# A change to a kernel

A Trainium2 kernel in raw Bass. Each change is traced through the code before it is run; then its result is given, and at the end why.

## The kernel

This version passes the check below. Parts that the changes do not touch are left out, as marked.

~~~python
from contextlib import ExitStack
import concourse.bass as bass
from concourse import mybir
F32 = mybir.dt.float32
F32R = mybir.dt.float32r
I32 = mybir.dt.int32
ALU = mybir.AluOpType
ACT = mybir.ActivationFunctionType
AX = mybir.AxisListType
P = 128
BATCH, CH, L = 8, 256, 512
HD = 8
HEADS = CH // HD
LB = L // P
TOK = BATCH * CH
TILES = TOK // P
HT = BATCH * HD
PAIRS = HT * HD
EXPERTS = 8
HID = L * 4 // 3
NC = -(-HID // P)
TB = TOK // 512
TOPK = 2
ST = 256
STEPS = (TOK * TOPK + EXPERTS * (ST - 1)) // ST
SLOTS = STEPS * ST
BLOCKS = 3 * NC
HC = NC // 2
TURNED = EXPERTS * NC
KROW = P + L
EPS = 1e-5
def positive(value):
    return not isinstance(value, int) or value > 0
def rows_of(c):
# ... lines 35 to 46 stand in the diff
    place = {"at": base}
    def sb(name, shape, dt=F32, at=None):
        size = 4
        for n in shape[1:]:
            size *= n
        if at is None:
            at = place["at"]
            place["at"] = at + (size + 31) // 32 * 32
        return nc.alloc_sbuf_tensor_at(name, shape, dt, offset=at)
    acc = sb("acc", [P, TILES, L])
    x_hi = sb("x_hi", [P, LB, TOK], F32R)
    x_lo = sb("x_lo", [P, LB, TOK], F32R)
    stage = place["at"]
# ... lines 60 to 63 left out
    w2_hi = sb("w2_hi", [P, NC, L], F32R)
    w2_lo = sb("w2_lo", [P, NC, L], F32R)
# ... lines 66 to 69 left out
    stage_end = place["at"]
    w_raw = sb("w_raw", [P, 2, 3 * L])
    router_area = place["at"]
    tokens_raw = sb("tokens_raw", [P, 2, ST // P, L])
    router_end = place["at"]
    x_hi_at = stage - 2 * LB * TOK * 4
    row_bytes = TOK * 4
    step_hi = [sb(f"step_hi{i}", [P, LB, ST], F32R, at=x_hi_at + 2 * i * row_bytes) for i in range(2)]
# ... lines 78 to 84 stand in the diff
    moments = sb("moments", [P, 2, 2])
    var_eps = sb("var_eps", [P, 2])
    minus_mean = sb("minus_mean", [P, 2])
# ... lines 88 to 94 left out
    wr_rows_at = place["at"]
    picked = sb("picked", [P, TILES, EXPERTS])
    slot = sb("slot", [P, TILES, EXPERTS])
    upto = [sb(f"upto{i}", [P, TILES, EXPERTS]) for i in range(2)]
# ... lines 99 to 107 stand in the diff
    table_end = 229368
    place["at"] = stage
    x_raw = sb("x_raw", [P, 2, L])
    c_raw = sb("c_raw", [P, 2, L])
    c_rev = sb("c_rev", [P, L])
    xn = sb("xn", [P, 2, L])
    yn = sb("yn", [P, L])
    qT = sb("qT", [P, 2, LB, P])
    cT = sb("cT", [P, 2, LB, P])
    t_raw = sb("t_raw", [P, 2, L])
    t_hi = sb("t_hi", [P, 2, L], F32R)
    t_lo = sb("t_lo", [P, 2, L], F32R)
# ... lines 120 to 124 left out
    turned = sb("turned", [P, 2, 3 * L])
    w1_nat = sb("w1_nat", [P, 2, L])
    w3_nat = sb("w3_nat", [P, 2, L])
    w2_nat = sb("w2_nat", [P, 2, LB, P])
    assert place["at"] <= router_end, (place["at"], router_end)
# ... lines 130 to 136 stand in the diff
    larger = sb("larger", [P, TILES, EXPERTS, EXPERTS])
    equal = sb("equal", [P, TILES, EXPERTS, EXPERTS])
    assert place["at"] <= router_end
    place["at"] = table_area
    before = sb("before", [P, EXPERTS, EXPERTS])
    earlier = sb("earlier", [P, P])
    ones = sb("ones", [P, P])
    limits = sb("limits", [P, TOK // ST])
    step_no = sb("step_no", [P, STEPS])
    per_expert = sb("per_expert", [P, 2, EXPERTS])
    pairs8 = sb("pairs8", [P, EXPERTS, EXPERTS])
    assert place["at"] <= table_end, (place["at"], table_end)
# ... lines 149 to 154 stand in the diff
        banks = [stack.enter_context(nc.psum_tensor(f"bank{i}", [P, 512], F32)) for i in range(8)]
        conv_ps = banks[0:4]
        q_ps, c_ps, y_ps, turn_ps = banks[4], banks[5], banks[6], banks[7]
        out_ps, u_ps, v_ps, w_ps = banks[0:4], banks[4], banks[5], banks[6:8]
        wr_ps, router_ps = banks[6], banks[7]
        zeroed = sem("zeroed"); ident_ready = sem("ident_ready"); kern_in = sem("kern_in")
        kern_skip = sem("kern_skip"); kpad_written = sem("kpad_written")
        x_in = [sem(f"x_in{i}") for i in range(2)]
        c_in = [sem(f"c_in{i}") for i in range(2)]
        t_in = [sem(f"t_in{i}") for i in range(2)]
        ln_steps = sem("ln_steps"); rstd_ready = sem("rstd_ready"); shift_ready = sem("shift_ready")
        c_reversed = sem("c_reversed"); xn_ready = sem("xn_ready")
        q_turned = sem("q_turned"); c_turned = sem("c_turned")
        qT_ready = sem("qT_ready"); cT_ready = sem("cT_ready")
        t_hi_ready = sem("t_hi_ready"); t_lo_ready = sem("t_lo_ready")
        kv_ready = sem("kv_ready"); kv_hi_ready = sem("kv_hi_ready"); kv_lo_ready = sem("kv_lo_ready")
        conv_done = sem("conv_done"); scaled_ready = sem("scaled_ready"); attn_ready = sem("attn_ready")
        attn_turned = sem("attn_turned"); acc_written = sem("acc_written"); yn_ready = sem("yn_ready")
        yn_turned = sem("yn_turned"); x_hi_ready = sem("x_hi_ready"); x_lo_ready = sem("x_lo_ready")
        yn_stored = sem("yn_stored")
        wr_in = sem("wr_in"); wr_turned = sem("wr_turned"); wr_hi_ready = sem("wr_hi_ready")
        wr_lo_ready = sem("wr_lo_ready"); logits_done = sem("logits_done")
# ... lines 177 to 185 stand in the diff
        turned_copied = sem("turned_copied")
        turned_stored = [sem(f"turned_stored{i}") for i in range(2)]
        tokens_turned = sem("tokens_turned"); tokens_hi_ready = sem("tokens_hi_ready")
        tokens_lo_ready = sem("tokens_lo_ready")
        w_turned = sem("w_turned"); w_hi_ready = sem("w_hi_ready"); w_lo_ready = sem("w_lo_ready")
        u_done = sem("u_done"); v_done = sem("v_done"); silu_ready = sem("silu_ready")
        hidden_ready = sem("hidden_ready")
# ... lines 193 to 200 stand in the diff
        def split3(hi_a, lo_a, hi_b, lo_b):
# ... lines 202 to 207 stand in the diff
            return (k + 1, TOKENS_AFTER.index(c - 1), 1 - p) if c - 1 in TOKENS_AFTER else None
        def weight_block(c, m, src, w1, w3, w2):
            rows = rows_of(c)
# ... lines 211 to 219 left out
        def _(sp):
            sp.dma_start(krows[:, P:KROW], ssm_kernel).then_inc(kern_in, 16)
            sp.dma_start(d_col[:, :], d_skip.rearrange("(h o) -> h o", o=1)).then_inc(kern_in, 16)
            def load_tile(t, p):
                if not (isinstance(t, int) and t < 2):
                    used = sp.to_reg(t - 1)
                    sp.wait_ge(xn_ready, used)
                    sp.wait_ge(c_reversed, used)
                for s in range(2):
                    sp.dma_start(acc[s * HT:(s + 1) * HT, bass.ds(t, 1), :].rearrange("p o l -> p (o l)"),
                                 x_heads[bass.ds(t, 1), s, :, :, :].rearrange("o b j l -> (o b) j l")
                                 ).then_inc(x_in[p], 16)
                    for raw, heads, landed in ((x_raw, x_heads, x_in), (c_raw, c_heads, c_in)):
                        sp.dma_start(raw[s * HT:(s + 1) * HT, p, :],
                                     heads[bass.ds(t, 1), s, :, :, :].rearrange("o b j l -> (o b) j l")
                                     ).then_inc(landed[p], 16)
            def load_table(t, s):
                if not (isinstance(t, int) and t < 1):
                    used = sp.to_reg(2 * t + s - 1)
                    sp.wait_ge(t_lo_ready, used)
                sp.dma_start(t_raw[:, s, :],
                             bass.AP(kpad.tensor, t * (2 * KROW) + (s * KROW + 1), [[1, P], [1, L]])
                             ).then_inc(t_in[s], 16)
            def load_nat(q, e, c):
                w1, w3, w2 = (sw1, sw3, sw2) if e is None else (
                    w[bass.ds(e, 1), :, :].rearrange("o r c -> (o r) c") for w in (ew1, ew3, ew2))
                rows, slot_no = rows_of(c), c % 2
                if not (isinstance(q, int) and q < 2):
                    used = 3 * q - 3
                    sp.wait_ge(w_turned, used if isinstance(q, int) else sp.to_reg(used))
# ... lines 250 to 254 left out
            def store_turned(q, c):
                done = 3 * q + 3
                sp.wait_ge(turned_copied, done if isinstance(q, int) else sp.to_reg(done))
                sp.dma_start(turned_dram[bass.ds(q, 1), :, :].rearrange("o p l -> (o p) l"),
                             turned[:, c % 2, :]).then_inc(turned_stored[c % 2], 16)
            def store_yn(t):
                done = t + 1 if isinstance(t, int) else sp.to_reg(t + 1)
                sp.wait_ge(yn_ready, done)
                sp.dma_start(yn_dram.rearrange("(t p) l -> t p l", p=P)[bass.ds(t, 1), :, :
# ... lines 264 to 271 left out
            load_table(0, 0)
            load_table(0, 1)
            load_nat(0, 0, 0)
# ... lines 275 to 282 stand in the diff
                store = [(NC * e + HC * p + (i - 2 * HC), (HC * p + i) % NC) for i in range(HC)]
                tiles = not (isinstance(t, int) and t >= TILES)
                def load_chunk_ahead(i):
                    q, expert, c = load[i]
                    shared = isinstance(q, int) and q >= TURNED
# ... lines 288 to 304 left out
            with sp.Fori(2, TILES // 2) as half:
                for p in range(2):
                    ahead(2 * half + p, p, half)
            sp.dma_start(wr_rows[:, :], wr).then_inc(wr_in, 16)
            ahead(TILES, 0, EXPERTS)
            ahead(TILES + 1, 1, EXPERTS)
# ... lines 311 to 320 stand in the diff
                sp.dma_start(results[bass.ds(step, 1), :, :, :].rearrange("o p i l -> (o p) i l"),
                             result[:, slot_no, :, :]).then_inc(result_stored[slot_no], 16)
            def load_step(step, back):
                expert = sp.value_load(expert_of_step[0:1, bass.ds(step, 1)], min_val=0, max_val=EXPERTS - 1)
                for c in range(NC):
                    split = BLOCKS * step + (BLOCKS + 3 * c - 3)
                    sp.wait_ge(w_lo_ready, split if isinstance(step, int) else sp.to_reg(split))
                    sp.dma_start(w_raw[:, c % 2, :],
                                 turned_dram.rearrange("(e c) p l -> e c p l", c=NC)[bass.ds(expert, 1), c, :, :
                                                                                    ].rearrange("o p l -> (o p) l")
# ... lines 331 to 361 stand in the diff
            nc.gpsimd.memset(before[:, :, :], 1.0).then_inc(masks_filled, 1)
            nc.gpsimd.memset(earlier[:, :], 1.0).then_inc(masks_filled, 1)
            nc.gpsimd.memset(ones[:, :], 1.0).then_inc(masks_ready, 1)
            pool.wait_ge(masks_filled, 2)
            nc.gpsimd.affine_select(out=before[:, :, :], in_=before[:, :, :], compare_op=ALU.is_gt, fill=0.0,
                                    base=0, pattern=[[1, EXPERTS], [-1, EXPERTS]], channel_multiplier=0
                                    ).then_inc(masks_ready, 1)
            nc.gpsimd.affine_select(out=earlier[:, :], in_=earlier[:, :], compare_op=ALU.is_gt, fill=0.0,
                                    base=0, pattern=[[1, P]], channel_multiplier=-1).then_inc(masks_ready, 1)
            nc.gpsimd.iota(limits[:, :], [[ST, TOK // ST]], base=0, channel_multiplier=0,
# ... lines 372 to 379 stand in the diff
                                        ).then_inc(rstd_ready, 1)
                pool.wait_ge(rstd_ready, n)
                nc.gpsimd.tensor_tensor(shift[:, k:k + 1], minus_mean[:, k:k + 1], rstd[:, k:k + 1], ALU.mult
# ... lines 383 to 389 left out
            def product(g, s, p, k, tile):
# ... lines 391 to 395 left out
                one = cT[:, p, k, s * HT:(s + 1) * HT].rearrange("p (b j) -> p b j", j=HD)
                nc.gpsimd.tensor_tensor(kv[:, k % 2, :].rearrange("p (b j i) -> p b j i", j=HD, i=HD),
                                        one.unsqueeze(3).broadcast_to([P, BATCH, HD, HD]),
                                        one.unsqueeze(2).broadcast_to([P, BATCH, HD, HD]),
                                        ALU.mult).then_inc(kv_ready, 1)
# ... lines 401 to 425 left out
            with pool.Fori(1, TILES // 2 - 1) as half:
                step(2 * half, 0)
                step(2 * half + 1, 1)
# ... lines 429 to 465 stand in the diff
                for i in range(ST // P):
                    pool.indirect_dma_start(tokens_raw[:, p, i, :], None, yn_dram,
                                            bass.IndirectOffsetOnAxis(ids_now[:, p, i:i + 1], 0)
                                            ).then_inc(tokens_in[p], 16)
            gather_tokens(0, 0, 0)
            gather_tokens(1, 1, 0)
            with pool.Fori(1, STEPS // 2) as half:
# ... lines 473 to 487 stand in the diff
                act.wait_ge(c_in[p], use)
                if not (isinstance(t, int) and t < 1):
                    act.wait_ge(c_turned, t)
                nc.scalar.activation(c_rev[:, :], c_raw[:, p, ::-1], ACT.Copy).then_inc(c_reversed, 1)
            def normalise_x(t, p, n):
# ... lines 493 to 495 left out
                nc.scalar.activation(xn[:, p, :], x_raw[:, p, :], ACT.Identity, bias=shift[:, 0:1],
                                     scale=rstd[:, 0:1]).then_inc(xn_ready, 1)
            def round_table(g, s, use):
# ... lines 499 to 501 left out
                nc.scalar.activation(t_hi[:, s, :], t_raw[:, s, :], ACT.Copy).then_inc(t_hi_ready, 1)
            def copy_turned(h, p, j):
                i, m = j // 3, j % 3
                n = (BLOCKS * h) + (BLOCKS // 2 * p + j)
                act.wait_ge(w_turned, n + 1)
                if m == 0 and not (isinstance(h, int) and NC * h + HC * p + i < 2):
                    act.wait_ge(turned_stored[(HC * p + i) % 2], 16 * (HC * h) + 16 * ((HC * p + i) // 2))
                nc.scalar.activation(turned[:, (HC * p + i) % 2, m * L:(m + 1) * L], turn_ps[:, :], ACT.Copy
                                     ).then_inc(turned_copied, 1)
            def round_product(g, s, k):
# ... lines 512 to 514 left out
                nc.scalar.activation(kv_hi[:, s, k, :], kv[:, k % 2, :], ACT.Copy).then_inc(kv_hi_ready, 1)
            def keep_q(t, p):
# ... lines 517 to 519 left out
                nc.scalar.activation(qT[:, p, :, :].rearrange("p k c -> p (k c)"), q_ps[:, :], ACT.Copy
                                     ).then_inc(qT_ready, 1)
            def keep_c(t, p):
# ... lines 523 to 525 left out
                nc.scalar.activation(cT[:, p, :, :].rearrange("p k c -> p (k c)"), c_ps[:, :], ACT.Copy
                                     ).then_inc(cT_ready, 1)
            def normalise_y(t, n):
# ... lines 529 to 532 left out
                nc.scalar.activation(yn[:, :].unsqueeze(1), acc[:, bass.ds(t, 1), :], ACT.Identity,
                                     bias=shift[:, 1:2], scale=rstd[:, 1:2]).then_inc(yn_ready, 1)
            def round_x(t):
                act.wait_ge(yn_turned, t + 1)
                nc.scalar.activation(x_hi[:, :, bass.ds(t * P, P)], y_ps[:, :].rearrange("p (k c) -> p k c", c=P),
                                     ACT.Copy).then_inc(x_hi_ready, 1)
# ... lines 539 to 583 left out
            with act.Fori(1, TILES // 2 - 1) as half:
# ... lines 585 to 591 left out
            for c in range(NC):
                for m in range(3):
                    n = 3 * c + m
                    act.wait_ge(w_turned, 3 * TURNED + n + 1)
                    dst, src = weight_block(c, m, w_ps[n % 2][:, :], w1_hi, w3_hi, w2_hi)
                    nc.scalar.activation(dst, src, ACT.Copy).then_inc(w_hi_ready, 1)
            def round_weights(step, c, m):
                if m == 0:
                    act.wait_ge(w_in[c % 2], (16 * HC) * step + 16 * (c // 2 + 1))
                dst, src = weight_block(c, m, w_raw[:, c % 2, m * L:(m + 1) * L], w1_hi, w3_hi, w2_hi)
                nc.scalar.activation(dst, src, ACT.Copy).then_inc(w_hi_ready, 1)
            def round_tokens(step, i, p):
                act.wait_ge(tokens_turned, 2 * step + (i + 1))
                nc.scalar.activation(step_hi[p][:, :, i * P:(i + 1) * P],
                                     w_ps[i][:, :].rearrange("p (k c) -> p k c", c=P), ACT.Copy
                                     ).then_inc(tokens_hi_ready, 1)
            act.wait_ge(wr_turned, 1)
            nc.scalar.activation(wr_hi[:, :, :], wr_ps[:, 0:LB * EXPERTS].rearrange("p (k e) -> p k e", e=EXPERTS),
                                 ACT.Copy).then_inc(wr_hi_ready, 1)
            for tb in range(TB):
                act.wait_ge(logits_done, tb + 1)
                nc.scalar.activation(logitsT[:, tb, :], banks[tb][0:EXPERTS, :], ACT.Copy).then_inc(logitsT_ready, 1)
            act.wait_ge(route_steps, 3)
            nc.scalar.activation(probs[:, :, :], logits[:, :, :], ACT.Exp).then_inc(exp_ready, 1)
            def unit(n, c, width, split=None, tokens=None):
# ... lines 617 to 626 left out
                nc.scalar.activation(h_hi[0:rows, c % 2, 0:width], hidden[0:rows, 0:width], ACT.Copy
# ... lines 628 to 631 left out
                    round_tokens(*tokens)
            def keep_result(step, p):
                for i in range(ST // P):
# ... lines 635 to 641 stand in the diff
                    unit(tb * NC + c, c % NC, 512)
            for c in range(1, NC + 1):
                unit((TB - 1) * NC + c, c % NC, 512 if c < NC else ST, split_with(-1, c) if c > 1 else None,
                     tokens_with(-1, c, 1))
            def step(k, p):
                for c in range(1, NC + 1):
                    unit(unit_no(k, c), c % NC, ST, split_with(k, c), tokens_with(k, c, p))
# ... lines 649 to 654 stand in the diff
                result_fills = half * 16
# ... lines 656 to 664 stand in the diff
            nc.vector.tensor_tensor(krows[:, P:P + 1], krows[:, P:P + 1], d_col[:, :], ALU.add).then_inc(kern_skip, 1)
            def moments_of(src, n, k):
                stats_done = 4 * n - 3 if isinstance(n, int) else dve.to_reg(4 * n - 3)
# ... lines 668 to 672 left out
                nc.vector.tensor_scalar(var_eps[:, k:k + 1], moments[:, k, 1:2], EPS, None, ALU.add
                                        ).then_inc(ln_steps, 1)
                nc.vector.tensor_scalar(minus_mean[:, k:k + 1], moments[:, k, 0:1], -1.0, None, ALU.mult
                                        ).then_inc(ln_steps, 1)
            def moments_x(t, p, n, use):
                if not isinstance(t, int):
                    t, use = dve.to_reg(t), dve.to_reg(use)
# ... lines 680 to 688 left out
            def contract(g, s, p, k, tile):
# ... lines 690 to 693 left out
                q = qT[:, p, k, s * HT:(s + 1) * HT].rearrange("p (b i) -> p b i", i=HD)
                nc.vector.tensor_tensor(scaled[:, k % 2, :].rearrange("p (b j i) -> p b j i", j=HD, i=HD),
                                        conv_ps[k][:, :].rearrange("p (b j i) -> p b j i", j=HD, i=HD),
                                        q.unsqueeze(2).broadcast_to([P, BATCH, HD, HD]), ALU.mult
# ... lines 698 to 701 left out
                nc.vector.tensor_reduce(attnT[:, p, k, s * HT:(s + 1) * HT],
                                        scaled[:, k % 2, :].rearrange("p (n i) -> p n i", i=HD), AX.X, ALU.add
                                        ).then_inc(attn_ready, 1)
            def add_residual(t, p, n):
                dve.wait_ge(attn_turned, t + 1)
                nc.vector.tensor_tensor(acc[:, bass.ds(t, 1), :], y_ps[:, :].unsqueeze(1),
                                        acc[:, bass.ds(t, 1), :], ALU.add).then_inc(acc_written, 1)
# ... lines 709 to 711 left out
                    dve.wait_ge(yn_ready, t)
                moments_of(acc[:, bass.ds(t, 1), :], n, 1)
            def split_x(t):
# ... lines 715 to 721 stand in the diff
            moments_x(0, 0, 1, 64)
            for k in range(LB):
                split_block(0, 0, k)
# ... lines 725 to 742 left out
            with dve.Fori(1, TILES // 2 - 1) as half:
# ... lines 744 to 753 left out
            def split_weights(step, c, m):
                dve.wait_ge(w_hi_ready, BLOCKS * step + (BLOCKS + 3 * c + m + 1))
                low_part(c, m, w_raw[:, c % 2, m * L:(m + 1) * L])
# ... lines 757 to 770 left out
            top, total, inverse = (per_tile[:, i, :] for i in range(3))
            done = [0]
            def chained(instruction):
                done[0] += 1
                instruction.then_inc(route_steps, 1)
                dve.wait_ge(route_steps, done[0])
            dve.wait_ge(masks_ready, 5)
            dve.wait_ge(logits_turned, 1)
            chained(nc.vector.tensor_copy(logits[:, :, :], router_ps[:, 128:256].rearrange("p (t e) -> p t e", e=EXPERTS)))
            chained(nc.vector.tensor_reduce(top, logits[:, :, :], AX.X, ALU.max))
            chained(nc.vector.tensor_tensor(logits[:, :, :], logits[:, :, :], top.unsqueeze(2).broadcast_to(by_tile),
                                            ALU.subtract))
            dve.wait_ge(exp_ready, 1)
            chained(nc.vector.tensor_reduce(total, probs[:, :, :], AX.X, ALU.add))
            chained(nc.vector.reciprocal(inverse, total))
            chained(nc.vector.tensor_tensor(probs[:, :, :], probs[:, :, :], inverse.unsqueeze(2).broadcast_to(by_tile),
                                            ALU.mult))
            other = probs[:, :, :].unsqueeze(2).broadcast_to(pairwise)
            mine = probs[:, :, :].unsqueeze(3).broadcast_to(pairwise)
            chained(nc.vector.tensor_tensor(larger[:, :, :, :], other, mine, ALU.is_gt))
            chained(nc.vector.tensor_tensor(equal[:, :, :, :], other, mine, ALU.is_equal))
            chained(nc.vector.tensor_tensor(equal[:, :, :, :], equal[:, :, :, :],
                                            before[:, :, :].unsqueeze(1).broadcast_to(pairwise), ALU.mult))
            chained(nc.vector.tensor_tensor(larger[:, :, :, :], larger[:, :, :, :], equal[:, :, :, :], ALU.add))
            chained(nc.vector.tensor_reduce(rank[:, :, :], larger[:, :, :, :], AX.X, ALU.add))
            chained(nc.vector.tensor_scalar(picked[:, :, :], rank[:, :, :], TOPK - 0.5, None, ALU.is_lt))
            picked_at = done[0]
            assert picked_at == PICKED_STEP
            def slots():
# ... lines 800 to 802 left out
                chained(nc.vector.tensor_copy(upto[0][:, :, :], in_tile))
                a = 0
                for d in (1, 2, 4, 8):
                    chained(nc.vector.tensor_copy(upto[1 - a][:, 0:d, :], upto[a][:, 0:d, :]))
                    chained(nc.vector.tensor_tensor(upto[1 - a][:, d:, :], upto[a][:, d:, :], upto[a][:, :TILES - d, :],
                                                    ALU.add))
                    a = 1 - a
                all_picks = upto[a][:, TILES - 1, :]
                steps_of, first_step = per_expert[:, 0, :], per_expert[:, 1, :]
                chained(nc.vector.tensor_tensor(pairs8[:, :, :], all_picks.unsqueeze(2).broadcast_to([P, EXPERTS, EXPERTS]),
                                                limits[:, :].unsqueeze(1).broadcast_to([P, EXPERTS, EXPERTS]), ALU.is_gt))
                chained(nc.vector.tensor_reduce(steps_of, pairs8[:, :, :], AX.X, ALU.add))
                chained(nc.vector.tensor_tensor(pairs8[:, :, :], before[:, :, :],
                                                steps_of.unsqueeze(1).broadcast_to([P, EXPERTS, EXPERTS]), ALU.mult))
                chained(nc.vector.tensor_reduce(first_step, pairs8[:, :, :], AX.X, ALU.add))
                chained(nc.vector.tensor_tensor(by_step[:, :, :], step_no[:, :].unsqueeze(2).broadcast_to([P, STEPS, EXPERTS]),
# ... lines 819 to 824 stand in the diff
                chained(nc.vector.tensor_tensor(slot[:, :, :], slot[:, :, :], first_step.unsqueeze(1).broadcast_to(by_tile),
                                                ALU.add))
                for r in range(TOPK):
                    chained(nc.vector.tensor_scalar(picked[:, :, :], rank[:, :, :], float(r), None, ALU.is_equal))
                    chained(nc.vector.tensor_tensor(upto[0][:, :, :], picked[:, :, :], slot[:, :, :], ALU.mult))
                    chained(nc.vector.tensor_reduce(top, upto[0][:, :, :], AX.X, ALU.add))
                    nc.vector.tensor_copy(route[:, :, r], top).then_inc(route_ready, 1)
                    chained(nc.vector.tensor_tensor(upto[0][:, :, :], picked[:, :, :], probs[:, :, :], ALU.mult))
# ... lines 833 to 841 stand in the diff
                    split_weights(*split, 0)
                dve.wait_ge(silu_ready, n + 1)
                if c < NC - 1:
# ... lines 845 to 847 left out
                nc.vector.tensor_tensor(hidden[0:rows, 0:width], silu_u[0:rows, 0:width],
                                        (u_ps if c == NC - 1 else v_ps)[0:rows, 0:width], ALU.mult
# ... lines 850 to 859 left out
            def add_shared(tb):
                for i in range(4):
                    dve.wait_ge(out_done, 4 * tb + (i + 1))
                    tile = acc[:, bass.ds(4 * tb + i, 1), :]
                    nc.vector.tensor_tensor(tile, tile, out_ps[i][:, :].unsqueeze(1), ALU.add).then_inc(out_read, 1)
# ... lines 865 to 872 left out
            with dve.Fori(1, TB - 1) as tb:
# ... lines 874 to 876 left out
            for c in range(1, NC + 1):
                unit((TB - 1) * NC + c, c % NC, 512 if c < NC else ST, split_with(-1, c) if c > 1 else None,
                     tokens_with(-1, c, 1))
            add_shared(TB - 1)
            def step(k, p):
                for c in range(1, NC + 1):
                    unit(unit_no(k, c), c % NC, ST, split_with(k, c), tokens_with(k, c, p))
            step(0, 0)
            step(1, 1)
            with dve.Fori(1, (STEPS - 1) // 2) as half:
                step(2 * half, 0)
# ... lines 888 to 903 stand in the diff
            def turn(dst, src, rows=P, cols=P, step=P, signal=None, count=LB):
                for k in range(count):
                    last = nc.tensor.transpose(dst[0:cols, k * step:k * step + rows], src(k), ident[0:rows, 0:rows])
# ... lines 907 to 926 left out
            def turn_weights(c, m, bank):
                if m < 2:
                    raw = (w1_nat, w3_nat)[m]
                    turn(bank, lambda k: raw[:, c % 2, k * P:(k + 1) * P], signal=w_turned)
                else:
                    turn(bank, lambda k: w2_nat[:, c % 2, k, :], signal=w_turned)
# ... lines 933 to 979 left out
            with pe.Fori(1, TILES // 2 - 1) as half:
# ... lines 981 to 993 left out
            pe.wait_ge(turned_copied, 3 * TURNED)
            for c in range(NC):
                pe.wait_ge(nat_in[c % 2], 48 * (TURNED // 2 + c // 2 + 1))
# ... lines 997 to 1004 left out
            for tb in range(TB):
# ... lines 1006 to 1025 left out
            def up(n, c, which, x_cols, width, w_ready):
# ... lines 1027 to 1033 left out
                if isinstance(w_ready, int) and not isinstance(read, int):
                    read = pe.to_reg(read)
# ... lines 1036 to 1047 left out
            def down(n, c, w_ready, out_banks, read):
# ... lines 1049 to 1051 left out
                for i, bank in enumerate(out_banks):
                    if c == 0 and positive(read(i)):
                        pe.wait_ge(out_read, read(i))
# ... lines 1055 to 1062 left out
            def shared_up(n, tb, c, which):
                cols = bass.ds(tb * 512, 512)
                up(n, c, which, lambda k: (x_hi[:, k, cols], x_lo[:, k, cols]), 512, 3 * c + which + 1)
            def shared_down(n, tb, c):
                down(n, c, 3 * c + 3, out_ps, lambda i: 4 * tb + (i - 3))
            def step_up(k, c, which, p):
                if c == 0 and which == order(0)[0]:
                    pe.wait_ge(tokens_lo_ready, 2 * k + 2)
                up(unit_no(k, c), c, which, lambda b: (step_hi[p][:, b, :], step_lo[p][:, b, :]), ST,
                   BLOCKS * k + (BLOCKS + 3 * c + which + 1))
            def step_down(k, c, p):
                first = isinstance(k, int) and k == 0
                down(unit_no(k, c), c, BLOCKS * k + (BLOCKS + 3 * c + 3), out_ps[2 * p:2 * p + 2],
                     lambda i: 4 * TB if first else 4 * TB + 2 * k - 2)
# ... lines 1077 to 1088 left out
            with pe.Fori(1, TB - 1) as tb:
                shared_block(tb)
            tb = TB - 1
            for c in range(1, NC + 1):
# ... lines 1093 to 1098 left out
                if c - 1 in TOKENS_AFTER:
                    turn_tokens(0, TOKENS_AFTER.index(c - 1), 0, 16 * (ST // P))
# ... lines 1101 to 1110 left out
            step(0, 0, 16 * (ST // P))
            step(1, 1, 2 * 16 * (ST // P))
            with pe.Fori(1, (STEPS - 1) // 2) as half:
                step(2 * half, 0, half * (16 * (ST // P)) + 16 * (ST // P))
                step(2 * half + 1, 1, half * (16 * (ST // P)) + 2 * 16 * (ST // P))
            k = STEPS - 1
# ... lines 1117 to 1123 left out
def kernel(**inputs):
# ... lines 1125 to 1130 left out
    for name in _INS:
        a = _np.ascontiguousarray(inputs[name])
        arrays[f"in_{name}_dram"] = a
        args.append(nc.dram_tensor(f"in_{name}_dram", a.shape, _mybir.dt.from_np(a.dtype), kind="ExternalInput").ap())
    out = nc.dram_tensor("out_0_dram", (BATCH, CH, L), _mybir.dt.float32, kind="ExternalOutput").ap()
    build(nc, *args, out)
    r = _run(nc, [arrays], core_ids=[0])
    return r.results[0]["out_0_dram"]
~~~

## The check

Each version is built for the chip and then run in the instruction-level simulator with its race detector on. The run must end, and the outputs must be finite and agree with the reference within bounds. A version can fail by a data race, a semaphore race, a deadlock, NaN or inf, wrong values, a read of memory that it has not written, or a refusal by the build. The simulator fills memory that was never written with NaN and refuses most reads of bytes that still belong to an earlier tile. The race detector takes semaphore waits and drains, with what follows from them, as order. Queue order serves between TensorE's matmuls and transposes, except in the row-tile case below; on another engine it does not order a compute instruction's write after an earlier compute instruction's read, whatever the distance. It also counts as data races, when nothing orders them, two engines on one PSUM bank and 32-partition quadrant, reads included; two matmuls from different row tiles of one tiling mode into one bank and quadrant; and two Pool instructions in which different Q7 cores both read or both write the same 16 partitions, the cores being counted from each operand's start partition. A wait on an engine's compute instruction covers its earlier compute instructions. Most reads of SBUF or PSUM bytes last written under another tensor's name are refused, padding included.

## Change 1, to the kernel above

~~~diff
--- before.py
+++ after.py
@@ -35,12 +35,12 @@
     return min(P, HID - c * P)
 W1_AT = 64
 PICKED_STEP = 12
-BACK = 6
+MIN_STEPS = TOK * TOPK // ST
 TOKENS_AFTER = (1, 3)
 def build(nc, x, ctx_in, ssm_kernel, d_skip, sw1, sw2, sw3, ew1, ew2, ew3, wr, out):
     kpad = nc.dram_tensor("kpad", (HEADS, KROW), F32, kind="Internal").ap()
     yn_dram = nc.dram_tensor("yn_rows", (TOK, L), F32, kind="Internal").ap()
-    token_of_slot = nc.dram_tensor("token_of_slot", (SLOTS, 1), I32, kind="Internal").ap()
+    slot_entries = nc.dram_tensor("slot_entries", (SLOTS, 2), F32, kind="Internal").ap()
     turned_dram = nc.dram_tensor("turned_weights", (TURNED, P, 3 * L), F32, kind="Internal").ap()
     result_dram = nc.dram_tensor("result_by_slot", (SLOTS, L), F32, kind="Internal").ap()
     base = 16512
@@ -78,7 +78,6 @@
     step_lo = [sb(f"step_lo{i}", [P, LB, ST], F32R, at=x_hi_at + (2 * i + 1) * row_bytes) for i in range(2)]
     x_lo_at = x_hi_at + LB * TOK * 4
     result = sb("result", [P, 2, ST // P, L], at=x_lo_at)
-    chosen = sb("chosen", [P, BACK, TOPK, L], at=x_lo_at + 2 * (ST // P) * L * 4)
     ident = sb("ident", [P, P])
     minus_half = sb("minus_half", [P, 1])
     stats = sb("stats", [P, 2, 6])
@@ -99,9 +98,12 @@
     wr_rows = sb("wr_rows", [EXPERTS, L], at=wr_rows_at)
     per_tile = sb("per_tile", [P, 3, TILES])
     gate = sb("gate", [P, TOPK, TILES])
-    route = sb("route", [P, TILES, TOPK + 1], I32)
-    route_now = sb("route_now", [P, TOPK + 1], I32)
-    ids = sb("ids", [P, SLOTS // P], I32)
+    route = sb("route", [P, TILES, TOPK], I32)
+    entry = sb("entry", [P, TILES, TOPK, 2])
+    route_now = sb("route_now", [P, TOPK], I32)
+    entry_now = sb("entry_now", [P, TOPK, 2])
+    entries = sb("entries", [P, SLOTS // P, 2])
+    stores_used = sb("stores_used", [P, 2], I32)
     ids_now = sb("ids_now", [P, 2, ST // P], I32)
     expert_of_step = sb("expert_of_step", [P, STEPS], I32)
     table_area = place["at"]
@@ -130,7 +132,7 @@
     kern_area = x_lo_at + LB * TOK * 4 - 4096
     krows = sb("krows", [HEADS, KROW], at=kern_area)
     d_col = sb("d_col", [HEADS, 1], at=kern_area + KROW * 4)
-    zero_ids = sb("zero_ids", [P, SLOTS // P], I32, at=kern_area + KROW * 4 + 32)
+    zero_entries = sb("zero_entries", [P, SLOTS // P * 2], at=kern_area + KROW * 4 + 32)
     place["at"] = router_area
     logitsT = sb("logitsT", [EXPERTS, TB, 512])
     place["at"] = router_area
@@ -149,6 +151,8 @@
     place["at"] = router_area
     by_step = sb("by_step", [P, STEPS, EXPERTS])
     step_expert = sb("step_expert", [P, STEPS])
+    is_used = sb("is_used", [P, 2 * (STEPS // 2 + 1)])
+    used = sb("used", [P, 2])
     with ExitStack() as stack:
         def sem(name):
             return stack.enter_context(nc.semaphore(name))
@@ -177,9 +181,9 @@
         logitsT_ready = sem("logitsT_ready"); logits_turned = sem("logits_turned")
         masks_filled = sem("masks_filled"); masks_ready = sem("masks_ready")
         route_steps = sem("route_steps"); exp_ready = sem("exp_ready"); counted = sem("counted")
-        zero_ids_ready = sem("zero_ids_ready"); ids_cleared = sem("ids_cleared")
+        zeros_ready = sem("zeros_ready"); entries_cleared = sem("entries_cleared")
         route_ready = sem("route_ready"); route_copied = sem("route_copied")
-        ids_written = sem("ids_written"); ids_in = sem("ids_in"); ids_copied = sem("ids_copied")
+        entries_written = sem("entries_written"); entries_in = sem("entries_in"); ids_copied = sem("ids_copied")
         w_in = [sem(f"w_in{i}") for i in range(2)]
         tokens_in = [sem(f"tokens_in{i}") for i in range(2)]
         nat_in = [sem(f"nat_in{i}") for i in range(2)]
@@ -193,8 +197,9 @@
         h_hi_ready = sem("h_hi_ready"); h_lo_ready = sem("h_lo_ready")
         out_done = sem("out_done"); out_read = sem("out_read")
         result_stored = [sem(f"result_stored{i}") for i in range(2)]
-        chosen_in = [sem(f"chosen_in{i}") for i in range(BACK)]
-        chosen_added = sem("chosen_added"); out_written = sem("out_written")
+        results_cleared = sem("results_cleared")
+        results_added = [sem(f"results_added{i}") for i in range(4)]
+        out_written = sem("out_written")
         x_heads = x.rearrange("b (t s j) l -> t s b j l", s=2, j=HD)
         c_heads = ctx_in.rearrange("b (t s j) l -> t s b j l", s=2, j=HD)
         out_heads = out.rearrange("b (t s j) l -> t s b j l", s=2, j=HD)
@@ -202,6 +207,7 @@
             return ((hi_a, hi_b), (hi_a, lo_b), (lo_a, hi_b))
         def unit_no(step, c):
             return TB * NC + step * NC + c
+        results = result_dram.rearrange("(k i p) l -> k p i l", i=ST // P, p=P)
         def split_with(k, c):
             return (k, NC - 1) if c == 1 else (k + 1, c - 2)
         def tokens_with(k, c, p):
@@ -275,8 +281,9 @@
             load_nat(1, 0, 1)
             load_table(1, 0)
             load_table(1, 1)
-            sp.wait_ge(zero_ids_ready, 1)
-            sp.dma_start(token_of_slot.rearrange("(p c) o -> p (c o)", p=P), zero_ids[:, :]).then_inc(ids_cleared, 16)
+            sp.wait_ge(zeros_ready, 1)
+            sp.dma_start(slot_entries.rearrange("(p c) o -> p (c o)", p=P), zero_entries[:, :]
+                         ).then_inc(entries_cleared, 16)
             def ahead(t, p, e):
                 load = [(NC * e + HC * p + (i - 4), e - 1 if HC * p + i < 4 else e, (HC * p + i - 4) % NC)
                         for i in range(HC)]
@@ -311,10 +318,14 @@
             store_yn(TILES - 1)
             for c in range(2, NC):
                 load_nat(TURNED + c, None, c)
-            sp.wait_ge(ids_written, 16 * TOPK * TILES)
-            sp.dma_start(ids[:, :], token_of_slot.rearrange("(c p) o -> p (c o)", p=P),
-                         allow_slow_non_contiguous=True).then_inc(ids_in, 16)
-            results = result_dram.rearrange("(k i p) l -> k p i l", i=ST // P, p=P)
+            sp.wait_ge(zeros_ready, 2)
+            for k in range(MIN_STEPS, STEPS):
+                sp.dma_start(results[k, :, :, :].rearrange("p i l -> p i l"),
+                             w_raw[:, 0, 0:ST // P * L].rearrange("p (i l) -> p i l", l=L)
+                             ).then_inc(results_cleared, 16)
+            sp.wait_ge(entries_written, 16 * TOPK * TILES)
+            sp.dma_start(entries[:, :, :], slot_entries.rearrange("(c p) o -> p c o", p=P),
+                         allow_slow_non_contiguous=True).then_inc(entries_in, 16)
             def store_result(step, slot_no):
                 copied = 4 * TB + 2 * step + 2
                 sp.wait_ge(out_read, copied if isinstance(copied, int) else sp.to_reg(copied))
@@ -331,31 +342,31 @@
                                  ).then_inc(w_in[c % 2], 16)
                     if c == 2 and back is not None:
                         store_result(step - 2, back)
-            for i in range(2):
-                sp.wait_ge(turned_stored[i], 16 * (TURNED // 2))
-            sp.wait_ge(w_turned, 3 * (TURNED + NC))
+            sp.wait_ge(results_cleared, 16 * (STEPS - MIN_STEPS))
             load_step(0, None)
             load_step(1, None)
             load_step(2, 0)
             with sp.Fori(1, (STEPS - 1) // 2) as half:
                 load_step(2 * half + 1, 1)
                 load_step(2 * half + 2, 0)
-            store_result(STEPS - 2, (STEPS - 2) % 2)
-            store_result(STEPS - 1, (STEPS - 1) % 2)
-            with sp.Fori(0, TILES) as t:
-                tile_added = sp.to_reg(TOPK * t + TOPK)
-                sp.wait_ge(chosen_added, tile_added)
-                for s in range(2):
-                    sp.dma_start(out_heads[bass.ds(t, 1), s, :, :, :].rearrange("o b j l -> (o b) j l"),
-                                 acc[s * HT:(s + 1) * HT, bass.ds(t, 1), :].rearrange("p o l -> p (o l)")
-                                 ).then_inc(out_written, 16)
+            with sp.Fori(0, TILES // 4) as quarter:
+                added = sp.to_reg(quarter * (16 * TOPK) + 16 * TOPK)
+                for i in range(4):
+                    sp.wait_ge(results_added[i], added)
+                    t = 4 * quarter + i
+                    for s in range(2):
+                        sp.dma_start(out_heads[bass.ds(t, 1), s, :, :, :].rearrange("o b j l -> (o b) j l"),
+                                     acc[s * HT:(s + 1) * HT, bass.ds(t, 1), :].rearrange("p o l -> p (o l)")
+                                     ).then_inc(out_written, 16)
+            for i in range(2):
+                sp.wait_ge(result_stored[i], 16 * ((STEPS + 1 - i) // 2))
             sp.wait_ge(out_written, 16 * 2 * TILES)
         @block.gpsimd
         def _(pool):
             nc.gpsimd.memset(krows[:, 0:P], 0.0).then_inc(zeroed, 1)
             nc.gpsimd.memset(minus_half[:, :], -0.5).then_inc(zeroed, 1)
             nc.gpsimd.memset(ident[:, :], 0.0).then_inc(zeroed, 1)
-            nc.gpsimd.memset(zero_ids[:, :], 0).then_inc(zero_ids_ready, 1)
+            nc.gpsimd.memset(zero_entries[:, :], 0.0).then_inc(zeros_ready, 1)
             pool.wait_ge(zeroed, 3)
             nc.gpsimd.affine_select(out=ident[:, :], in_=ident[:, :], compare_op=ALU.not_equal, fill=1.0,
                                     base=0, pattern=[[-1, P]], channel_multiplier=1).then_inc(ident_ready, 1)
@@ -372,8 +383,8 @@
                            allow_small_or_imprecise_dtypes=True).then_inc(masks_ready, 1)
             nc.gpsimd.iota(step_no[:, :], [[1, STEPS]], base=0, channel_multiplier=0,
                            allow_small_or_imprecise_dtypes=True).then_inc(masks_ready, 1)
-            nc.gpsimd.iota(route[:, :, TOPK:TOPK + 1], [[P, TILES], [1, 1]], base=0, channel_multiplier=1
-                           ).then_inc(route_ready, 1)
+            nc.gpsimd.iota(entry[:, :, :, 0:1], [[P, TILES], [0, TOPK], [1, 1]], base=0, channel_multiplier=1,
+                           allow_small_or_imprecise_dtypes=True).then_inc(route_ready, 1)
             def ln_tail(n, k):
                 pool.wait_ge(ln_steps, 4 * n)
                 nc.gpsimd.tensor_tensor(rstd[:, k:k + 1], var_eps[:, k:k + 1], minus_half[:, :], ALU.pow
@@ -429,37 +440,44 @@
             step(TILES - 2, 0)
             step(TILES - 1, 1)
             ln_tail(2 * TILES, 1)
-            pool.wait_ge(route_ready, 5)
-            pool.wait_ge(ids_cleared, 16)
+            for i in range(2):
+                pool.wait_ge(turned_stored[i], 16 * (TURNED // 2))
+            pool.wait_ge(w_turned, 3 * (TURNED + NC))
+            nc.gpsimd.memset(w_raw[:, 0, 0:ST // P * L], 0.0).then_inc(zeros_ready, 1)
+            pool.wait_ge(route_ready, 6)
+            pool.wait_ge(entries_cleared, 16)
             with pool.Fori(0, TILES) as t:
                 nc.gpsimd.tensor_copy(route_now[:, :], route[:, bass.ds(t, 1), :].rearrange("p o r -> p (o r)")
                                       ).then_inc(route_copied, 1)
-                copied, free = pool.to_reg(t + 1), pool.to_reg(t * (16 * TOPK) + 16)
+                nc.gpsimd.tensor_copy(entry_now[:, :, :], entry[:, bass.ds(t, 1), :, :].rearrange("p o r e -> p (o r) e")
+                                      ).then_inc(route_copied, 1)
+                copied, free = pool.to_reg(2 * t + 2), pool.to_reg(t * (16 * TOPK) + 16)
                 for r in range(TOPK):
-                    pool.wait_ge(route_ready, 5)
+                    pool.wait_ge(route_ready, 6)
                     if r == 0:
                         pool.wait_ge(route_copied, copied)
                     else:
-                        pool.wait_ge(ids_written, free)
-                    pool.indirect_dma_start(token_of_slot, bass.IndirectOffsetOnAxis(route_now[:, r:r + 1], 0),
-                                            route_now[:, TOPK:TOPK + 1], None).then_inc(ids_written, 16)
+                        pool.wait_ge(entries_written, free)
+                    pool.indirect_dma_start(slot_entries, bass.IndirectOffsetOnAxis(route_now[:, r:r + 1], 0),
+                                            entry_now[:, r, :], None).then_inc(entries_written, 16)
                 written = pool.to_reg(t * (16 * TOPK) + 16 * TOPK)
-                pool.wait_ge(ids_written, written)
-            pool.wait_ge(ids_in, 16)
+                pool.wait_ge(entries_written, written)
+            pool.wait_ge(entries_in, 16)
             pool.wait_ge(yn_stored, 16 * TILES)
-            pool.wait_ge(route_ready, 5)
+            pool.wait_ge(route_ready, 6)
             def gather_tokens(step, p, before_it):
                 if not isinstance(before_it, int):
                     before_it = pool.to_reg(before_it * 16)
-                    pool.wait_ge(ids_in, 16)
+                    pool.wait_ge(entries_in, 16)
                     pool.wait_ge(tokens_in[p], before_it)
                 elif before_it:
                     pool.wait_ge(tokens_in[p], 16 * before_it)
-                nc.gpsimd.tensor_copy(ids_now[:, p, :], ids[:, bass.ds(step * (ST // P), ST // P)]).then_inc(ids_copied, 1)
+                nc.gpsimd.tensor_copy(ids_now[:, p, :].unsqueeze(2), entries[:, bass.ds(step * (ST // P), ST // P), 0:1]
+                                      ).then_inc(ids_copied, 1)
                 copied, free = step + 1, 2 * step - 2
                 if not isinstance(step, int):
                     copied, free = pool.to_reg(copied), pool.to_reg(free)
-                pool.wait_ge(ids_in, 16)
+                pool.wait_ge(entries_in, 16)
                 pool.wait_ge(ids_copied, copied)
                 if not (isinstance(step, int) and step < 2):
                     pool.wait_ge(tokens_turned, free)
@@ -473,15 +491,19 @@
                 gather_tokens(2 * half, 0, (ST // P) * half)
                 gather_tokens(2 * half + 1, 1, (ST // P) * half)
             gather_tokens(STEPS - 1, 0, (ST // P) * (STEPS // 2))
+            stored = [pool.value_load(stores_used[0:1, i:i + 1], min_val=16, max_val=16 * ((STEPS + 1 - i) // 2))
+                      for i in range(2)]
             for i in range(2):
-                pool.wait_ge(result_stored[i], 16 * ((STEPS + 1 - i) // 2))
-            for t in range(TILES):
-                if t >= BACK:
-                    pool.wait_ge(chosen_added, TOPK * (t - BACK + 1))
+                pool.wait_ge(results_cleared, 16 * (STEPS - MIN_STEPS))
+                pool.wait_ge(result_stored[i], stored[i])
+            for quarter in range(TILES // 4):
                 for r in range(TOPK):
-                    pool.indirect_dma_start(chosen[:, t % BACK, r, :], None, result_dram,
-                                            bass.IndirectOffsetOnAxis(route[:, t, r:r + 1], 0)
-                                            ).then_inc(chosen_in[t % BACK], 16)
+                    for i in range(4):
+                        if quarter or r:
+                            pool.wait_ge(results_added[i], 16 * TOPK * quarter + 16 * r)
+                        pool.indirect_dma_start(acc[:, 4 * quarter + i, :], None, result_dram,
+                                                bass.IndirectOffsetOnAxis(route[:, 4 * quarter + i, r:r + 1], 0),
+                                                compute_op=ALU.add).then_inc(results_added[i], 16)
         @block.scalar
         def _(act):
             def reverse_ctx(t, p, use):
@@ -635,7 +657,8 @@
                     act.wait_ge(out_done, 4 * TB + 2 * step + (i + 1))
                     if i == 0 and not (isinstance(step, int) and step < 2):
                         act.wait_ge(result_stored[p], result_fills)
-                    nc.scalar.activation(result[:, p, i, :], out_ps[2 * p + i][:, :], ACT.Copy).then_inc(out_read, 1)
+                    nc.scalar.activation(result[:, p, i:i + 1, :], out_ps[2 * p + i][:, :].unsqueeze(1), ACT.Copy,
+                                         scale=entries[:, bass.ds(step * (ST // P) + i, 1), 1]).then_inc(out_read, 1)
             unit(0, 0, 512)
             with act.Fori(0, TB - 1) as tb:
                 for c in range(1, NC + 1):
@@ -649,6 +672,8 @@
                 keep_result(k, p)
             result_fills = 0
             act.wait_ge(out_read, 4 * TB)
+            act.wait_ge(entries_in, 16)
+            act.wait_ge(results_cleared, 16 * (STEPS - MIN_STEPS))
             step(0, 0)
             step(1, 1)
             with act.Fori(1, (STEPS - 1) // 2) as half:
@@ -656,9 +681,14 @@
                 step(2 * half, 0)
                 step(2 * half + 1, 1)
             result_fills = 16 * ((STEPS - 1) // 2)
+            def store_last(step, p):
+                act.wait_ge(out_read, 4 * TB + 2 * step + 2)
+                act.dma_start(results[step, :, :, :], result[:, p, :, :]).then_inc(result_stored[p], 16)
+            store_last(STEPS - 2, 1)
             for c in range(1, NC):
                 unit(unit_no(STEPS - 1, c), c, ST, split_with(STEPS - 1, c) if c == 1 else None)
             keep_result(STEPS - 1, 0)
+            store_last(STEPS - 1, 0)
         @block.vector
         def _(dve):
             dve.wait_ge(kern_in, 32)
@@ -715,7 +745,7 @@
                 dve.wait_ge(x_hi_ready, t + 1)
                 if isinstance(t, int) and t == 0:
                     dve.wait_ge(kpad_written, 16)
-                    dve.wait_ge(ids_cleared, 16)
+                    dve.wait_ge(entries_cleared, 16)
                 nc.vector.tensor_tensor(x_lo[:, :, bass.ds(t * P, P)], y_ps[:, :].rearrange("p (k c) -> p k c", c=P),
                                         x_hi[:, :, bass.ds(t * P, P)].bitcast(F32), ALU.subtract
                                         ).then_inc(x_lo_ready, 1)
@@ -819,6 +849,12 @@
                                                 first_step.unsqueeze(1).broadcast_to([P, STEPS, EXPERTS]), ALU.is_ge))
                 chained(nc.vector.tensor_reduce(step_expert[:, :], by_step[:, :, :], AX.X, ALU.add))
                 nc.vector.tensor_scalar(expert_of_step[:, :], step_expert[:, :], -1.0, None, ALU.add).then_inc(route_ready, 1)
+                chained(nc.vector.tensor_reduce(used[:, 0:1], steps_of.unsqueeze(1), AX.X, ALU.add))
+                chained(nc.vector.memset(is_used[:, STEPS:], 0.0))
+                chained(nc.vector.tensor_scalar(is_used[:, 0:STEPS], step_no[:, :], used[:, 0:1], 16.0, ALU.is_lt,
+                                                ALU.mult))
+                chained(nc.vector.tensor_reduce(used[:, :], is_used[:, :].rearrange("p (h i) -> p i h", i=2), AX.X, ALU.add))
+                nc.vector.tensor_copy(stores_used[:, :], used[:, :]).then_inc(route_ready, 1)
                 chained(nc.vector.tensor_tensor(slot[:, :, :], upto[a][:, :, :], in_tile, ALU.subtract))
                 chained(nc.vector.tensor_tensor(slot[:, :, :], slot[:, :, :], within, ALU.add))
                 chained(nc.vector.tensor_scalar(first_step, first_step, float(ST), None, ALU.mult))
@@ -833,9 +869,9 @@
                     chained(nc.vector.tensor_reduce(gate[:, r, :], upto[0][:, :, :], AX.X, ALU.add))
                 chained(nc.vector.tensor_tensor(total, gate[:, 0, :], gate[:, 1, :], ALU.add))
                 chained(nc.vector.reciprocal(inverse, total))
-                chained(nc.vector.tensor_tensor(gate[:, :, :], gate[:, :, :], inverse.unsqueeze(1).broadcast_to([P, TOPK, TILES]),
-                                                ALU.mult))
-                nc.vector.tensor_copy(per_tile[:, 0, :], inverse).then_inc(route_ready, 1)
+                nc.vector.tensor_tensor(entry[:, :, :, 1].rearrange("p t r -> p r t"), gate[:, :, :],
+                                        inverse.unsqueeze(1).broadcast_to([P, TOPK, TILES]), ALU.mult
+                                        ).then_inc(route_ready, 1)
             def unit(n, c, width, split=None, tokens=None):
                 rows = rows_of(c)
                 if split:
@@ -888,16 +924,6 @@
                 step(2 * half + 1, 1)
             for c in range(1, NC):
                 unit(unit_no(STEPS - 1, c), c, ST, split_with(STEPS - 1, c) if c == 1 else None)
-            dve.wait_ge(out_read, 4 * TB + 2 * STEPS)
-            dve.wait_ge(route_ready, 5)
-            for t in range(TILES):
-                dve.wait_ge(chosen_in[t % BACK], 16 * TOPK * (t // BACK + 1))
-                for r in range(TOPK):
-                    if r:
-                        dve.wait_ge(chosen_added, TOPK * t + r)
-                    nc.vector.scalar_tensor_tensor(out=acc[:, t, :], in0=chosen[:, t % BACK, r, :],
-                                                   scalar=gate[:, r, t:t + 1], in1=acc[:, t, :],
-                                                   op0=ALU.mult, op1=ALU.add).then_inc(chosen_added, 1)
         @block.tensor
         def _(pe):
             pe.wait_ge(ident_ready, 1)
~~~

### Trace

1. Hunks in order.
 - `BACK` goes and `MIN_STEPS` = 4096//256 = 16 comes. STEPS = 6136//256 = 23, SLOTS = 5888.
 - `slot_entries` (5888, 2) F32 replaces the id table. `chosen` is removed.
 - `entry`, `entry_now`, `entries`, `stores_used`, `zero_entries`, `is_used` and `used` are new.
 - Semaphores are renamed; `results_cleared` and `results_added[4]` are new.
 - SP clears result rows of steps 16..22, loads `entries`, stores fewer results and writes `out` per quarter.
 - Pool zeroes part of `w_raw`, scatters pairs, waits on loaded store counts and gathers into `acc` with add.
 - ACT scales by the gate and stores the last two steps. DVE computes store counts and loses the final combine.

2. Space. `zero_entries` takes 46·2·4 = 368 bytes at kern_area + 2560 + 32, ending at 2960, under 4096. The persistent tables grow by roughly 448 bytes (`entry` 256, `entries` +192, `entry_now` and `stores_used` 32 each, `route` −64). Lines 88 to 94 are left out, so no total can be formed. In the router area, `by_step` 736 + `step_expert` 96 + `is_used` 96 + `used` 32 is far below 8192.

3. Are the new tables written before being read? `slot_entries` is cleared as 92 floats on each of 128 partitions, all 5888·2 words. The iota fills field 0 of `entry` with 128t + p, and DVE fills field 1 with gate times inverse, so both fields exist. `x_lo` later covers `zero_entries`, and `dve.wait_ge(entries_cleared, 16)` at t = 0 holds that back.

4. `route_ready` count: iota 1, `expert_of_step` 1, `stores_used` 1, two route copies, the `entry` product 1, which makes 6. The waits say 6. The total needs both engines' increments, so no subset can pass it.

5. Scatter, t = 0: the two copies make `route_copied` 2, and the wait is `2 * t + 2`. The r = 1 transfer waits `entries_written` ≥ 16, then the tail waits 32. At t = 7 the copies reach 16, free is 240 and the tail is 256; at t = 15 they reach 32, 496 and 512. `entry_now` is rewritten only after the tail wait. SP then waits 16·2·16 = 512. These agree.

6. The `w_raw` memset: could it hit live bytes? The moved waits stand before it: `turned_stored[i]` ≥ 16·24 and `w_turned` ≥ 3·54 = 162. The last transposes stand behind the attention work in PE's printed order, so stage readers are behind the wait. SP reads the zeros after `zeros_ready` ≥ 2. It refills `w_raw` only after `sp.wait_ge(results_cleared, 16 * (STEPS - MIN_STEPS))`, 112 from seven transfers.

7. Could that wait stall? SP has already issued `load_nat(TURNED + c, ...)` and its turned stores before waiting on `zeros_ready`. The shared transposes precede routing and need nothing from Pool's scatter in the printed lines. No cycle appears.

8. Count of stores. `used[:, 0:1]` sums the steps of all experts. `is_used` has 24 columns: 0..22 from the comparison times 16, and column 23 by `memset(is_used[:, STEPS:], 0.0)`. The reduction by parity gives, for 20 used steps, 160 and 160; for 23, 192 and 176. At least 16 steps are always used, so both lie within the `value_load` bounds. The chained waits cover the rewrite of `used`.

9. `result_stored` is now raised from two queues. SP stores step 0 inside `load_step(2, 0)`, steps 1 and 2 in the first trip and 19 and 20 in the last. ACT stores 21 and 22, so slot 0 totals 12 and slot 1 totals 11. Can a later store meet an earlier threshold? Filling step 2 waits `result_stored[0]` ≥ 16, step 20 waits 160, and step 22 waits 176. Each store in a slot therefore follows completion of its predecessor, and a threshold of 160 means exactly the first ten.

10. ACT's own transfer: `act.wait_ge(out_read, 4 * TB + 2 * step + 2)` needs 60 at step 21 and 62 at step 22, the totals then reached. That waits for the activation writing `result`. The Trainium skill lists ACT as an HWDGE issuer, so a plain store is legal there.

11. Gate scaling: `entries[:, bass.ds(step * 2 + i, 1), 1]` is [P, 1]. Slot (2·step + i)·128 + p matches both the `(c p)` load and the `(k i p)` result layout. `entries_in` is awaited before step 0. Unassigned slots carry token 0 and gate 0, giving finite zeros.

12. Accumulating gather. The Trainium skill assigns accumulation to SWDGE, and Pool issues it. It also warns that nothing holds the destination bytes between read and write. For i = 0, r = 1 waits 16, quarter 1 waits 32 then 48, and the last quarter 96 then 112; each tile has one add in flight. SP waits 32, 64, 96 and 128 before writing `out`. DVE's shared additions come first: ACT waits `out_read` ≥ 16 before step 0, and Pool waits on stores behind that.

13. Removed DVE combine: its waits on `chosen_in`, `out_read` and `route_ready` go with its reads. The gate product moved into `entry`, so the sum is unchanged apart from rounding order.

14. Does a gather race with stores Pool no longer waits for? With 20 used steps, the stores of 20, 21 and 22 may still run. The indices name only slots below 20·256, while those stores cover rows 5120..5887, so actual bytes are disjoint. The source operand, however, is all of `result_dram`. Rows 4096 upward are zeroed and Pool waits `results_cleared` ≥ 112, so even a whole-tensor read finds written memory. A checker counting the entire operand would report a race; the printed lines do not show that it does, and the rows touched do not overlap.

15. Ending: SP waits both full store totals, 192 and 176, then `out_written` ≥ 512.

16. Ranking. No certain fault emerged. The riskiest new access is the gather from `result_dram` beside the unused-step stores; `pool.wait_ge(result_stored[i], stored[i])` closes it for every row the indices can name. A pass is expected, with a DRAM data race as the main alternative.

Verdict before the run: it passes the check (chance of passing: 62 in 100).

### Result

The version passed the check.

## Why change 1 passed

A near version failed with a semaphore race:

~~~text
SemaphoreRace: SP (I-7448) waits for semaphore $180 results_added0 >= 32, which can be met by Pool (I-1448) (incremented it to 16), Pool (I-1461) (incremented it to 32) and also by Pool (I-1448) (incremented it to 16), Pool (I-1476) (incremented it to 48): on hardware the wait may pass after either.
~~~

From that version to this one:

~~~diff
--- before.py
+++ after.py
@@ -500,5 +500,5 @@
                 for r in range(TOPK):
                     for i in range(4):
-                        if r:
+                        if quarter or r:
                             pool.wait_ge(results_added[i], 16 * TOPK * quarter + 16 * r)
                         pool.indirect_dma_start(acc[:, 4 * quarter + i, :], None, result_dram,
~~~

The easiest break is the shared counter `results_added[i]`. Pool raises it for tiles i, 4 + i, 8 + i and 12 + i, while SP waits on it before writing `out`. In this version every accumulate after the first on a counter waits for all earlier ones: thresholds 16, 32, 48, up to 112. When SP waits for 32, the next accumulate cannot have been issued until 32 was already reached, so only the first two can meet the wait.

The near version guards with `if r:`, so the r = 0 gather of quarter 1 has no wait. Its message says exactly that: SP's wait for 32 can be met by I-1448 and I-1461, or by I-1448 and I-1476 (likely quarter 1, r = 0). SP could then write tile i to `out` while its second add is still outstanding. `if quarter or r:` removes that.

The deciding rule is the message's: a wait that different increments can meet is a race. The Trainium skill supports it for DMA: two transfers in flight on one semaphore can fill each other's count, and completion does not follow issue order. The harm on a chip was not run.

The trace in hindsight. The forecast was right. Step 12 decided it: its thresholds 16, 32, 48, 96 and 112 recount correctly. But it reads the waits as "each tile has one add in flight". The waits at 32 and 96 open a new quarter and so another tile; they protect SP's count, which the trace does not say.

Step 14's doubt about a checker counting the entire operand did not come true in this run: no race was reported, though how many steps the inputs used is not printed. Step 16 names the store overlap as riskiest, while the near version broke on the counter. Step 6 rests on left-out PE lines for the last transposes, step 7 partly, and step 2 leaves the space total open; the build accepted it.

To carry over. When several DMAs raise one semaphore and another engine waits on intermediate totals, check that each transfer which an awaited total does not count is issued only after that total is reached or after the wait for it, also where the loop moves on to a different tile.
